# A change to a kernel

A Trainium2 kernel in raw Bass. Each change is traced through the code before it is run; then its result is given, and at the end why.

## The inputs

From the reference program:

~~~python
kernel_name = 'mk_decoder_preln_d1_seqx_r8_14d6cb'
~~~

The reference program's inputs, by name, type and shape:

~~~text
x: float32 [8, 128, 256]
ctx_2048: float32 [8, 128, 256]
L0_attn_W_dq: float32 [256, 128]
L0_attn_W_uq: float32 [128, 224]
L0_attn_W_qr: float32 [128, 32]
L0_attn_W_dkv: float32 [256, 170]
L0_attn_W_ukv: float32 [170, 480]
L0_attn_W_kr: float32 [256, 32]
L0_attn_W_o: float32 [256, 256]
L0_attn_q_ln_w: float32 [128]
L0_attn_q_ln_b: float32 [128]
L0_attn_kv_ln_w: float32 [170]
L0_attn_kv_ln_b: float32 [170]
L0_xattn_Wh: float32 [2, 128, 128]
L0_xattn_wg_w: float32 [256, 256]
L0_xattn_wo_w: float32 [256, 256]
L0_xattn_gn_gamma: float32 [256]
L0_xattn_gn_beta: float32 [256]
L0_ffn_gate_w: float32 [16, 256]
L0_ffn_w_gate_up: float32 [16, 256, 352]
L0_ffn_w_down: float32 [16, 176, 256]
L0_ffn_shared_gate_up: float32 [256, 704]
L0_ffn_shared_down: float32 [352, 256]
~~~

## The kernel

This version passes the check below. Parts that the changes do not touch are left out, as marked.

~~~python
import numpy as np
import concourse.bass as bass
from concourse import mybir
from contextlib import ExitStack
T = 128
B = 8
D = 256
KD = D // 128
H, DH = 16, 16
HN = 14
NOPE = HN * DH
ROPE = (H - HN) * DH
# ... lines 13 to 17 left out
CH = 4
NC = H // CH
HD = 128
XH = D // HD
E = 16
I = 176
# ... lines 24 to 33 left out
C_ID, C_ROPE, C_HEAD, C_DECAY = 0, 128, 128 + 4 * DH, 128 + 4 * DH + 8
C_IOTA = C_DECAY + XH * T
# ... lines 36 to 38 left out
def constants():
# ... lines 40 to 47 left out
    for h in range(XH):
        expo = (p[None, :] - p[:, None]).astype(np.float64)
        decay = np.where(expo <= 0, (1.0 - 2.0 ** (-5.0 - h)) ** expo, 0.0)
        decay = decay / np.sqrt(decay.sum(-1))[None, :] / np.sqrt(float(HD))
        c[:, C_DECAY + h * T:C_DECAY + (h + 1) * T] = decay.T
    c[:, C_IOTA:C_IOTA + E] = np.arange(E)
    return c
def routing_constants():
    c = np.zeros((128, R_N), np.float32)
    p = np.arange(128)[:, None]
    c[:, R_THR:R_THR + B] = 128.0 * np.arange(B)
    c[:, R_LOW:R_LOW + E * E] = (np.arange(E)[None, :] < np.arange(E)[:, None]).reshape(1, -1)
    c[:, R_BLK:R_BLK + BLOCKS] = np.arange(BLOCKS)
    c[:, R_SLOT:R_SLOT + T] = np.arange(T)
    c[:, R_TOK:R_TOK + B] = T * np.arange(B)
    c[:, R_TOK + B:R_TOK + 2 * B] = p + 1
    c[:, R_DUMMY:R_DUMMY + BLOCKS] = DUMMY + T * np.arange(BLOCKS) + p + 1
    return c
def bf16_constants():
# ... lines 67 to 73 stand in the diff
    ctx = ExitStack()
    with ctx:
        def sb(name, shape, dt=f32):
            return ctx.enter_context(nc.sbuf_tensor(name, shape, dt))
        def sem(name):
            return ctx.enter_context(nc.semaphore(name))
        ffn_in = nc.dram_tensor("ffn_in", [B * T, D], f32).ap()
        expert_out = nc.dram_tensor("expert_out", [DUMMY + BLOCKS * T, D], f32).ap()
        tab = sb("tab", [128, C_N])
        wm_s = sb("wm_s", [128, KD, MW])
        idf = tab[:, C_ID:C_ID + 128]
        tabr = wm_s[:].rearrange("p k n -> p (k n)")[:, 0:R_N]
        tabb = sb("tabb", [128, 2 * 128], bf16)
        maskb, trib = (tabb[:, i * 128:(i + 1) * 128] for i in range(2))
        onesb = sb("onesb", [128, 128], bf16)
# ... lines 89 to 94 left out
        wh_s = sb("wh_s", [128, XH, HD])
# ... lines 96 to 104 left out
        qx_s = sb("qx_s", [128, B, 4, T])
        ck_s = sb("ck_s", [128, XH, B, T])
        cv_s = sb("cv_s", [128, B, XH, HD])
        kbd = sb("kbd", [128, 2, 2, 8, T])
        xh = sb("xh", [128, 2, D])
        xT = sb("xT", [128, 2, KD, T])
        lat = sb("lat", [128, 2, QP + KP])
        cqT = sb("cqT", [128, 2, T])
        ckvT = sb("ckvT", [KPH, 2, 2, T])
        qk = sb("qk", [128, 2, 2 * D])
        rope_t = sb("rope_t", [128, 2, 2, 2 * ROPE])
        v_s = sb("v_s", [128, 3, H, DH + 1])
        qkT = sb("qkT", [128, 2, 4, T])
        mx = sb("mx", [128, 2, CH])
        sc_s = sb("sc_s", [128, 2, CH, T])
        pr_s = sb("pr_s", [128, 2, CH, T])
        prT = sb("prT", [128, 2, CH, T])
        rden = sb("rden", [128, 2, H])
        o_s = sb("o_s", [128, 2, D])
# ... lines 124 to 131 stand in the diff
        rs = sb("rs", [128, 2, 2, 1])
        agp = sb("agp", [128, 2, 2, 2, 2])
        vep = sb("vep", [128, 2, 2, 2])
        rsp = sb("rsp", [128, 2, 2, 2])
        ag2 = sb("ag2", [128, 2, 2, 2])
        ve2 = sb("ve2", [128, 2, 2])
        rs2 = sb("rs2", [128, 2, 2])
        LX, LX1 = range(2)
        MIX, FFN = range(2)
        bank = [ctx.enter_context(nc.psum_tensor(f"bank{i}", [128, 512], f32)) for i in range(8)]
# ... lines 142 to 169 stand in the diff
         pool_gated, pe_cross_out, dve_x2_var, pool_x2_rstd, dve_ffn_in, pe_ffn_in_T, act_ffn_in_T,
         pe_logits) = [sem(n) for n in (
            "dve_decayed pe_mix dve_mix_var pool_mix_rstd dve_mix_normed pe_mix_T act_mix_T pool_gated "
            "pe_cross_out dve_x2_var pool_x2_rstd dve_ffn_in pe_ffn_in_T act_ffn_in_T pe_logits").split()]
        act_x2, pe_shared_up = sem("act_x2"), sem("pe_shared_up")
        (dve_logits, act_router_exp, dve_top2, pe_counts, dve_block_experts) = [sem(n) for n in (
            "dve_logits act_router_exp dve_top2 pe_counts dve_block_experts").split()]
        dve_slot_hot, pe_slot_table, dve_rows, dma_ffn_in = [sem(n) for n in "dve_slot_hot pe_slot_table dve_rows dma_ffn_in".split()]
        (pe_shared_gate, act_shared_silu, dve_shared_hidden, pe_shared_T, act_shared_T, pe_shared_down,
         dve_shared_added) = [sem(n) for n in (
            "pe_shared_gate act_shared_silu dve_shared_hidden pe_shared_T act_shared_T pe_shared_down "
            "dve_shared_added").split()]
        dma_gathered = [sem(f"dma_gathered{i}") for i in range(RB)]
        dma_scattered = [sem(f"dma_scattered{i}") for i in range(RB)]
        (pe_block_T, dve_block_T, pe_expert_up, act_expert_silu, dve_hidden, pe_hidden_T, act_hidden_T,
         pe_expert_down, dve_expert_out) = [sem(n) for n in (
            "pe_block_T dve_block_T pe_expert_up act_expert_silu dve_hidden pe_hidden_T act_hidden_T "
            "pe_expert_down dve_expert_out").split()]
        dma_token_outputs = [sem(f"dma_token_outputs{i}") for i in range(B)]
        dve_first_sum, dve_second_sum, dma_out = sem("dve_first_sum"), sem("dve_second_sum"), sem("dma_out")
# ... lines 190 to 194 left out
        prr = [pr_s[:].rearrange("p r h t -> p (r h t)"), 0]
# ... lines 196 to 198 left out
        aT = carve(scr, XH * T).rearrange("p (h t) -> p h t", h=XH)
        atmp = carve(scr, XH * T).rearrange("p (h t) -> p h t", h=XH)
        yh = [xh, xb]
        yT = [xT, bxT]
# ... lines 203 to 206 left out
        xfT = ck_s
# ... lines 208 to 229 left out
        qxr = [qx_s[:].rearrange("p b k t -> p (b k t)"), 0]
        hot = carve(qxr, B * T).bitcast(bf16).rearrange("p (n t) -> p n t", n=2 * B)
        num = carve(qxr, 2 * B * BLOCKS).rearrange("p (n b) -> p n b", n=2 * B)
        num_b = carve(qxr, 2 * B * BLOCKS).bitcast(bf16).rearrange("p (f n b) -> p f n b", f=2, n=2 * B)
        bx = carve(qxr, RB * D).rearrange("p (r n) -> p r n", r=RB)
        yg = [half.rearrange("p (r k d) -> p r k d", r=B // 2, k=2) for half in
              (cv_s[:].rearrange("p b h e -> p (b h e)"), gu_s[:].rearrange("p k e n -> p (k e n)")[:, 0:B * D])]
        yg = [yg[t // (B // 2)][:, t % (B // 2)] for t in range(B)]
        bs = carve(prr, 2 * I).rearrange("p (r n) -> p r n", r=2)
        bh = carve(prr, 2 * I).rearrange("p (r n) -> p r n", r=2)
        bhT = carve(ptr, 4 * T)[0:IH, :].rearrange("p (r k t) -> p r k t", r=2, k=2)
        idx = ptr[0][:, ptr[1]:].bitcast(i32)[:, 0:2 * BLOCKS].rearrange("p (k b) -> p k b", k=2)
        ids = ptr[0][:, ptr[1] + 64:ptr[1] + 64 + 4 * BLOCKS].rearrange("p (k b) -> p k b", k=4)
        def xpart(b):
            return [i for i, (lo, hi) in enumerate(XPARTS) if lo <= b < hi][0]
        block = ctx.enter_context(nc.Block())
# ... lines 246 to 256 stand in the diff
            sp.dma_start(wq_s[:], w_q).then_inc(ld_w_q, 16)
            sp.dma_start(tabb[:], table_b).then_inc(ld_table_b, 16)
            sp.dma_start(wkv_s[:], w_kv.rearrange("(k p) n -> p k n", p=KPH)).then_inc(ld_w_kv, 16)
# ... lines 260 to 266 stand in the diff
            sp.dma_start(gn_s[:], gn.rearrange("(k p) n -> p k n", p=128)).then_inc(ld_wg_wo, 16)
            sp.dma_start(gate_s[:], gate.rearrange("(k p) n -> p k n", p=128)).then_inc(ld_gate, 16)
            sp.dma_start(sgu_s[:], s_gu_d.rearrange("(k p) n -> p k n", p=128)).then_inc(ld_shared, 16)
            for k in range(KD):
                for e in range(0, E, 4):
                    sp.dma_start(gu_s[:, k, e:e + 4, :],
                                 w_gu[e:e + 4, k * 128:(k + 1) * 128, :].rearrange("e p n -> p e n")).then_inc(ld_gate_up, 16)
            for k in range(2):
                for e in range(0, E, 8):
                    sp.dma_start(dn_s[:, k, e:e + 8, :],
                                 w_dn[e:e + 8, k * IH:(k + 1) * IH, :].rearrange("e p n -> p e n")).then_inc(ld_down, 16)
            sp.wait_ge(pe_latents, B)
            sp.dma_start(tabr, table_r).then_inc(ld_table_r, 16)
            sp.wait_ge(pe_scores, NC * B)
            sp.dma_start(sdn_s[:, 0:2, :], s_dn_d[0:256, :].rearrange("(k p) n -> p k n", p=128)).then_inc(ld_shared, 16)
            sp.dma_start(sdn_s[0:SI - 256, 2, :], s_dn_d[256:SI, :]).then_inc(ld_shared, 16)
            for q in range(PAIRS):
                sp.wait_ge(dve_ffn_in, q + 1)
                sp.dma_start(ffn_in[2 * q * T:2 * (q + 1) * T, :].rearrange("(b p) d -> p b d", b=2),
                             x1_s[:, 2 * q:2 * q + 2, :]).then_inc(dma_ffn_in, 16)
            for r in range(RB):
                sp.wait_ge(dma_scattered[r], 16 * len(range(r, BLOCKS, RB)))
            for t in range(B):
                sp.dma_start(yg[t],
                             expert_out[0:SLOTS, :].rearrange("(k b p) d -> b p k d", k=2, b=B)[t]).then_inc(dma_token_outputs[t], 16)
            sp.wait_ge(dma_out, 16 * B)
        @block.gpsimd
        def _(pool):
# ... lines 295 to 304 left out
            def expand(b, g):
                pool.wait_ge(act_qk_T, b + 1)
                if b >= 2:
                    pool.wait_ge(pe_scores, NC * (b - 2) + 2 * (g + 1))
# ... lines 309 to 313 left out
            pool.wait_ge(ld_table, 16)
            tiles = lambda b: 0 <= b < B
            for i in range(-2, B + 2):
                if tiles(i - 2):
                    rsqrt(LX1, i - 2, dve_x1_var, pool_x1_rstd)
                if tiles(i + 2):
                    rsqrt_latent(i + 2)
                if tiles(i + 1):
# ... lines 322 to 324 left out
                if tiles(i + 1):
# ... lines 326 to 329 left out
            def gate_mix(q):
# ... lines 331 to 334 left out
                nc.gpsimd.tensor_tensor(zT[q % 2][:], qx_s[:, 2 * q:2 * q + 2, 0:KD, :].rearrange("p b k t -> p k b t"),
# ... lines 336 to 356 left out
            pool.wait_ge(dma_ffn_in, 16 * PAIRS)
            pool.wait_ge(dve_rows, 1)
            for i in range(BLOCKS + LAG):
                if i < BLOCKS:
                    if i >= RB:
                        pool.wait_ge(pe_block_T, i - RB + 1)
                    pool.indirect_dma_start(bx[:, i % RB, :], None, ffn_in[:],
                                            bass.IndirectOffsetOnAxis(ap=idx[:, 0, i:i + 1], axis=0)).then_inc(dma_gathered[i % RB], 16)
                k = i - LAG
                if k >= 0:
                    pool.wait_ge(dve_expert_out, k + 1)
                    pool.indirect_dma_start(expert_out[:], bass.IndirectOffsetOnAxis(ap=idx[:, 1, k:k + 1], axis=0),
                                            by[:, k % RB, :], None).then_inc(dma_scattered[k % RB], 16)
        @block.tensor
        def _(pe):
# ... lines 372 to 379 stand in the diff
            def front_project(b):
                pe.wait_ge(act_x_T, b + 1)
                if b >= 1:
                    pe.wait_ge(dve_queries, b)
                for k in range(KD):
                    last = mm(bank[4][:, 0:MW], xT[:, b % 2, k, :], wm_s[:, k, :], start=k == 0, stop=k == KD - 1)
                last.then_inc(pe_latents, 1)
            def latent_transpose(b):
                pe.wait_ge(dve_latents_normed, b + 1)
                tr(bank[4][:, 0:T], lat[:, b % 2, 0:QP], idf)
                for k in range(2):
                    last = tr(bank[4][0:KPH, (k + 1) * T:(k + 2) * T],
                              lat[:, b % 2, QP + k * KPH:QP + (k + 1) * KPH], idf)
                last.then_inc(pe_latents_T, 1)
            def keys_values(b):
                pe.wait_ge(act_latents, b + 1)
                if b >= 3:
                    pe.wait_ge(act_attn_T, b - 2)
                for k in range(2):
                    last = mm(bank[3][:, 0:NOPE + D], ckvT[:, b % 2, k, :], wkv_s[:, k, :], start=k == 0, stop=k == 1)
                last.then_inc(pe_keys_values, 1)
                mm(bank[4][:, 0:QW], cqT[:, b % 2, :], wq_s[:], start=True, stop=True).then_inc(pe_queries, 1)
            def qk_transpose(b):
                pe.wait_ge(dve_queries, b + 1)
                pe.wait_ge(act_keys_values, b + 1)
                pe.wait_ge(act_x_T, min(b + 2, B))
                for k in range(4):
                    last = tr(bank[5][:, k * T:(k + 1) * T], qk[:, b % 2, k * 128:(k + 1) * 128], idf)
                last.then_inc(pe_qk_T, 1)
            def scores(n):
                b, c = n // NC, n % NC
                g = c // 2
                if c == 0:
                    pe.wait_ge(act_qk_T, b + 1)
                if c % 2 == 0:
                    pe.wait_ge(pool_keys_spread, 2 * b + g + 1)
                if n >= 2:
                    pe.wait_ge(dve_masked, n - 1)
                h0 = (c % 2) * CH
                o = bank[n % 2][:].rearrange("p (h k) -> p h k", h=CH)
                mm(o, qkT[:, b % 2, g, :], kbd[:, b % 2, g, h0:h0 + CH, :], start=True, stop=True).then_inc(pe_scores, 1)
            def prob_transpose(n):
                pe.wait_ge(act_exp, n + 1)
                if n >= 1:
                    pe.wait_ge(act_probs_T, n)
                for h in range(CH):
                    last = tr(bank[2][:, h * T:(h + 1) * T], pr_s[:, n % 2, h, :], idf)
                last.then_inc(pe_probs_T, 1)
            def weigh_values(n):
                b, c = n // NC, n % NC
                pe.wait_ge(act_probs_T, n + 1)
                if c == 0 and b >= 1:
                    pe.wait_ge(dve_attn_normed, b)
                for h in range(CH):
                    hh = c * CH + h
                    last = mm(bank[6][:, hh * (DH + 1):(hh + 1) * (DH + 1)], prT[:, n % 2, h, :],
                              v_s[:, b % 3, hh, :], start=True, stop=True)
                last.then_inc(pe_weighed, 1)
            def out_bank(b):
                return bank[3] if b < B - 1 else bank[0]
            def out_transpose(b):
                pe.wait_ge(dve_attn_normed, b + 1)
                if 1 <= b < B - 1:
                    pe.wait_ge(act_x1_T, b)
                if b == B - 1:
                    pe.wait_ge(dve_masked, NC * B)
                for k in range(KD):
                    last = tr(out_bank(b)[:, k * T:(k + 1) * T], o_s[:, b % 2, k * 128:(k + 1) * 128], idf)
                last.then_inc(pe_attn_T, 1)
            def out_project(b):
                pe.wait_ge(act_attn_T, b + 1)
                pe.wait_ge(act_keys_values, min(b + 4, B))
                for k in range(KD):
                    last = mm(out_bank(b)[:, 0:D], oT[:, b % 2, k, :], wout_s[:, k, :], start=k == 0, stop=k == KD - 1)
                last.then_inc(pe_attn_out, 1)
            def cross_transpose(b):
                pe.wait_ge(dve_x1_normed, b + 1)
# ... lines 457 to 504 stand in the diff
                if m == KD - 1:
                    last.then_inc(pe_gates, 1)
            def cross_residual(q):
                if q == 0:
                    pe.wait_ge(act_x1_T, B - 1)
                if q >= 2:
                    pe.wait_ge(act_x2, q - 1)
                mm(bank[cross_bank[q % 2]][:], idf, x1_s[:, 2 * q:2 * q + 2, :].rearrange("p b d -> p (b d)"),
                   start=True, stop=False, skip_group_check=True)
            tiles = lambda b: 0 <= b < B
            def attention(n):
                if 0 <= n < NC * B:
                    scores(n)
                if 0 <= n - 2 < NC * B:
                    prob_transpose(n - 2)
                if 0 <= n - 3 < NC * B:
                    weigh_values(n - 3)
            pe.wait_ge(ld_identity, 16)
# ... lines 523 to 542 stand in the diff
                if i == 2:
                    pe.wait_ge(ld_w_out, 16)
                    pe.wait_ge(ld_wg_wo, 48)
                attention(NC * i)
                if tiles(i + 1):
                    keys_values(i + 1)
                if tiles(i + 2):
                    front_transpose(i + 2)
                if i == 0:
                    pe.wait_ge(act_ctx_values, 4)
                attention(NC * i + 1)
                if tiles(i - 2):
                    out_project(i - 2)
                if tiles(i + 2):
                    front_project(i + 2)
                attention(NC * i + 2)
                if tiles(i + 1):
# ... lines 560 to 567 stand in the diff
                if i == B - 2:
                    gates(0, 1)
                if i == B - 1:
                    gates(1, 0)
                if tiles(i - 1):
                    out_transpose(i - 1)
# ... lines 574 to 595 stand in the diff
            def cross_mix(q):
                pe.wait_ge(dve_decayed, 1)
                o = bank[mix_bank[q]][:].rearrange("p (b h e) -> p b h e", b=2, h=XH)
                for h in range(XH):
                    last = mm(o[:, :, h, :], aT[:, h, :], cv_s[:, 2 * q:2 * q + 2, h, :],
                              start=h == 0, stop=h == XH - 1, skip_group_check=True)
                last.then_inc(pe_mix, 1)
            def mix_transpose(q):
                pe.wait_ge(dve_mix_normed, q + 1)
                pe.wait_ge(act_mix_T, q) if q else pe.wait_ge(act_gates, 3)
                for b in range(2):
                    for k in range(KD):
                        last = tr(bank[2][:, (2 * k + b) * T:(2 * k + b + 1) * T],
                                  yh[q % 2][:, b, k * 128:(k + 1) * 128], idf)
                last.then_inc(pe_mix_T, 1)
            def cross_out(q):
                pe.wait_ge(pool_gated, q + 1)
                for b in range(2):
                    for k in range(KD):
                        last = mm(bank[cross_bank[q % 2]][:, b * D:(b + 1) * D], zT[q % 2][:, k, b, :], wo_s[:, k, :],
                                  start=False, stop=b == 1 and k == KD - 1, skip_group_check=True)
                last.then_inc(pe_cross_out, 1)
            def ffn_transpose(q):
# ... lines 619 to 621 left out
                for b in range(2):
                    for k in range(KD):
                        last = tr(bank[4][:, (2 * k + b) * T:(2 * k + b + 1) * T],
                                  x1_s[:, 2 * q + b, k * 128:(k + 1) * 128], idf)
                last.then_inc(pe_ffn_in_T, 1)
            def router(q):
                pe.wait_ge(act_ffn_in_T, q + 1)
                for b in (2 * q, 2 * q + 1):
                    for k in range(KD):
                        last = mm(bank[5][:, b * E:(b + 1) * E], xfT[:, k, b, :], gate_s[:, k, :],
                                  start=k == 0, stop=k == KD - 1)
                last.then_inc(pe_logits, 1)
            def shared_gate(b):
                pe.wait_ge(act_ffn_in_T, b // 2 + 1)
                pe.wait_ge(dve_shared_hidden, b - 1) if b >= 2 else pe.wait_ge(act_x2, (b + 1) * PAIRS // 2)
                for k in range(KD):
                    last = mm(bank[shared_bank[b % 2][0]][:, 0:SI], xfT[:, k, b, :], sgu_s[:, k, 0:SI],
                              start=k == 0, stop=k == KD - 1)
                last.then_inc(pe_shared_gate, 1)
            def shared_up(b):
                for k in range(KD):
                    last = mm(bank[shared_bank[b % 2][1]][:, 0:SI], xfT[:, k, b, :], sgu_s[:, k, SI:2 * SI],
                              start=k == 0, stop=k == KD - 1)
                last.then_inc(pe_shared_up, 1)
            def shared_transpose(b):
                pe.wait_ge(dve_shared_hidden, b + 1)
                pe.wait_ge(act_shared_T, b) if b else pe.wait_ge(act_ffn_in_T, PAIRS)
                for k in range(3):
                    r = min(128, SI - k * 128)
                    last = tr(bank[4][0:r, k * T:(k + 1) * T], sh[:, b % 2, k * 128:k * 128 + r], idf)
                last.then_inc(pe_shared_T, 1)
            def shared_down(b):
# ... lines 654 to 656 left out
                for k in range(3):
                    r = min(128, SI - k * 128)
                    last = mm(bank[0][:, 0:D], shT[0:r, b % 2, k, :], sdn_s[0:r, k, :], start=k == 0, stop=k == 2)
                last.then_inc(pe_shared_down, 1)
            def count_pairs():
# ... lines 662 to 664 left out
                for t in range(B - 1):
                    mm(rank[:, (t + 1) * E:].rearrange("p (t e) -> p t e", e=E), onesb[:],
                       mb[:, t:t + 1, :].to_broadcast([128, B - 1 - t, E]), start=t == 0, stop=False,
                       skip_group_check=True)
                mm(rank, trib, mb[:].rearrange("p t e -> p (t e)"), start=False, stop=True, skip_group_check=True)
                for t in range(B):
                    last = mm(bank[2][:, B * E:(B + 1) * E], onesb[:], mb[:, t, :], start=t == 0, stop=t == B - 1)
                last.then_inc(pe_counts, 1)
            def slot_table():
                pe.wait_ge(dve_slot_hot, 1)
                pe.wait_ge(pool_block_numbers, 1)
                for k in range(2):
                    for t in range(B):
                        for f in range(2):
                            last = mm(bank[5][:, k * BLOCKS:(k + 1) * BLOCKS], hot[:, k * B + t, :],
                                      num_b[:, f, k * B + t, :], start=t == 0 and f == 0, stop=t == B - 1 and f == 1)
                last.then_inc(pe_slot_table, 1)
            def block_transpose(slot, nth, i):
# ... lines 683 to 685 left out
                for k in range(KD):
                    last = tr(bank[6 + slot % 2][:, k * T:(k + 1) * T], bx[:, slot, k * 128:(k + 1) * 128], idf)
                last.then_inc(pe_block_T, 1)
            def hidden_transpose(i, par):
# ... lines 690 to 692 left out
                for k in range(2):
                    last = tr(bank[1][0:IH, k * T:(k + 1) * T], bh[:, par, k * IH:(k + 1) * IH], idf)
                last.then_inc(pe_hidden_T, 1)
            def expert_up(i, par, e):
# ... lines 697 to 699 left out
                for k in range(KD):
                    last = mm(bank[2 + par][:, 0:2 * I], bxT[:, par, k, :], gu_s[:, k, bass.ds(e, 1), :],
                              start=k == 0, stop=k == KD - 1)
                last.then_inc(pe_expert_up, 1)
            def expert_down(i, par, e):
                pe.wait_ge(act_hidden_T, i + 1)
                for k in range(2):
                    last = mm(bank[4 + par][:, 0:D], bhT[:, par, k, :], dn_s[:, k, bass.ds(e, 1), :],
# ... lines 708 to 714 left out
            def step(i, j, nth):
# ... lines 716 to 721 left out
            pe.wait_ge(ld_gate, 16)
# ... lines 723 to 774 left out
            with pe.Fori(0, FULL) as nth:
                for j in range(RB):
                    step(nth * RB + (j + 2), j, nth)
            for i in range(RB * FULL + 2, BLOCKS - 1):
                step(i, i - 2 - RB * FULL, FULL)
# ... lines 780 to 798 left out
        def _(act):
            copy = lambda o, i: nc.scalar.activation(o, i, ACT.Copy)
            def exps(n):
# ... lines 802 to 804 left out
                for h in range(CH):
                    last = nc.scalar.activation(pr_s[:, n % 2, h, :], sc_s[:, n % 2, h, :], ACT.Exp,
                                                bias=mx[:, n % 2, h:h + 1])
                last.then_inc(act_exp, 1)
            def kv_out(b):
# ... lines 810 to 812 left out
                if b >= 3:
                    act.wait_ge(pe_weighed, NC * (b - 2))
                copy(qk[:, b % 2, D:D + NOPE], bank[3][:, 0:NOPE])
                copy(v_s[:, b % 3, :, 0:DH], bank[3][:, NOPE:NOPE + D].rearrange("p (h d) -> p h d", h=H)).then_inc(act_keys_values, 1)
            def ot_out(b):
                act.wait_ge(pe_attn_T, b + 1)
                if b >= 2:
                    act.wait_ge(pe_attn_out, b - 1)
                copy(oT[:, b % 2, :, :].rearrange("p k t -> p (k t)"), bank[3 if b < B - 1 else 0][:, 0:D]).then_inc(act_attn_T, 1)
            def xT_out(b):
                act.wait_ge(pe_x_T, b + 1)
                if b >= 2:
                    act.wait_ge(pe_latents, b - 1)
                copy(xT[:, b % 2, :, :].rearrange("p k t -> p (k t)"), bank[5][:, 0:D]).then_inc(act_x_T, 1)
            def qkT_out(b):
                act.wait_ge(pe_qk_T, b + 1)
                if b >= 2:
                    act.wait_ge(pe_scores, NC * (b - 1))
                    act.wait_ge(pool_keys_spread, 2 * (b - 1))
                copy(qkT[:, b % 2, :, :].rearrange("p k t -> p (k t)"), bank[5][:, 0:4 * T]).then_inc(act_qk_T, 1)
            def prT_out(n):
                act.wait_ge(pe_probs_T, n + 1)
                if n >= 2:
                    act.wait_ge(pe_weighed, n - 1)
                copy(prT[:, n % 2, :, :].rearrange("p k t -> p (k t)"), bank[2][:]).then_inc(act_probs_T, 1)
            def x1T_out(b):
# ... lines 839 to 851 stand in the diff
                act.wait_ge(pe_latents_T, b + 1)
                if b >= 2:
                    act.wait_ge(pe_queries, b - 1)
                nc.scalar.activation(cqT[:, b % 2, :], bank[4][:, 0:T], ACT.Identity, scale=lnq_s[:, 0:1], bias=lnq_s[:, 1:2])
                for k in range(2):
# ... lines 857 to 878 stand in the diff
                    prT_out(n - 2)
# ... lines 880 to 897 stand in the diff
                    kv_out(i + 1)
                if tiles(i + 2):
                    xT_out(i + 2)
                attention(NC * i + 1)
                attention(NC * i + 2)
                if tiles(i + 1):
                    qkT_out(i + 1)
                if tiles(i - 2):
                    x1T_out(i - 2)
                if i >= 0:
                    prT_out(NC * i + 1)
                if tiles(i - 1):
                    ot_out(i - 1)
                if tiles(i + 2):
                    latents_out(i + 2)
# ... lines 913 to 929 stand in the diff
                if q >= 2:
                    act.wait_ge(pool_gated, q - 1)
                for k in range(KD):
                    last = nc.scalar.activation(yT[q % 2][:, k, :, :].rearrange("p b t -> p (b t)"),
                                                bank[2][:, 2 * k * T:2 * (k + 1) * T],
                                                ACT.Identity, scale=gn_s[:, k, 0:1], bias=gn_s[:, k, 1:2])
                last.then_inc(act_mix_T, 1)
            def xfT_out(q):
                act.wait_ge(pe_ffn_in_T, q + 1)
                copy(xfT[:, :, 2 * q:2 * q + 2, :], bank[4][:].rearrange("p (k b t) -> p k b t", k=KD, b=2)).then_inc(act_ffn_in_T, 1)
            def x2_out(q):
                act.wait_ge(pe_cross_out, q + 1)
                copy(x_s[:, 2 * q:2 * q + 2, :].rearrange("p b d -> p (b d)"), bank[cross_bank[q % 2]][:]).then_inc(act_x2, 1)
            def shared_silu(b):
                act.wait_ge(pe_shared_gate, b + 1)
# ... lines 945 to 947 left out
            def shT_out(b):
# ... lines 949 to 951 left out
                copy(shT[:, b % 2, 0:2, :].rearrange("p k t -> p (k t)"), bank[4][:, 0:2 * T])
                copy(shT[0:SI - 256, b % 2, 2, :], bank[4][0:SI - 256, 2 * T:3 * T]).then_inc(act_shared_T, 1)
# ... lines 954 to 980 left out
            def hT_out(i, par, first=False):
# ... lines 982 to 984 left out
                copy(bhT[:, par, :, :].rearrange("p k t -> p (k t)"), bank[1][0:IH, 0:2 * T]).then_inc(act_hidden_T, 1)
# ... lines 986 to 1005 left out
        def _(dve):
# ... lines 1007 to 1026 left out
            def mask_max(n):
                s = bank[n % 2][:].rearrange("p (h k) -> p h k", h=CH)
                dve.wait_ge(pe_scores, n + 1)
                if n >= 2:
                    dve.wait_ge(act_exp, n - 1)
                V.scalar_tensor_tensor(sc_s[:, n % 2, :, :], s, DH ** -0.5, maskb.unsqueeze(1).to_broadcast([128, CH, T]),
                                       ALU.mult, ALU.add).then_inc(dve_masked, 1)
                dve.wait_ge(dve_masked, n + 1)
# ... lines 1035 to 1061 left out
            def out_normalize(b):
                o = bank[6][:, 0:H * (DH + 1)].rearrange("p (h d) -> p h d", h=H)
                dve.wait_ge(pe_weighed, NC * (b + 1))
                link(V.reciprocal(rden[:, b % 2, :], o[:, :, DH]))
                if b >= 2:
                    dve.wait_ge(pe_attn_T, b - 1)
                V.tensor_tensor(o_s[:, b % 2, :].rearrange("p (h d) -> p h d", h=H), o[:, :, 0:DH],
                                rden[:, b % 2, :].unsqueeze(2).to_broadcast([128, H, DH]), ALU.mult).then_inc(dve_attn_normed, 1)
            def residual_attention(b):
                dve.wait_ge(pe_attn_out, b + 1)
# ... lines 1072 to 1074 left out
            def x1_normalize(b):
                dve.wait_ge(pool_x1_rstd, b + 1)
                if b >= 2:
                    dve.wait_ge(pe_x1_T, b - 1)
# ... lines 1079 to 1082 left out
            dve.wait_ge(ld_table, 16)
            dve.wait_ge(ld_table_b, 16)
            tiles = lambda b: 0 <= b < B
            def chunk(n):
                if 0 <= n < NC * B:
                    mask_max(n)
            for i in range(-2, B):
                chunk(NC * i)
                if 0 < i + 2 < B:
                    x_normalize(i + 2)
                if tiles(i + 1):
                    q_out(i + 1)
                chunk(NC * i + 1)
                if tiles(i - 2):
                    residual_attention(i - 2)
                    x1_normalize(i - 2)
                chunk(NC * i + 2)
                if tiles(i + 2):
                    latent_variance(i + 2)
                if tiles(i - 1):
                    out_normalize(i - 1)
                if tiles(i + 2):
                    latent_normalize(i + 2)
                chunk(NC * i + 3)
# ... lines 1107 to 1113 left out
            dve.wait_ge(pe_cross_scores, B)
            link(V.tensor_tensor(atmp, bank[7][:, 0:XH * T].rearrange("p (h t) -> p h t", h=XH),
                                 tab[:, C_DECAY:C_DECAY + XH * T].rearrange("p (h t) -> p h t", h=XH), ALU.mult))
# ... lines 1117 to 1243 left out
            def bT_out(i, par, first=False):
# ... lines 1245 to 1247 left out
                V.tensor_copy(bxT[:, par, :, :].rearrange("p k t -> p (k t)"), bank[6 + par][:, 0:D]).then_inc(dve_block_T, 1)
# ... lines 1249 to 1286 left out
                    shared_add(EARLY + 1)
                    dve.wait_ge(dve_shared_added, B)
                for k in range(2):
                    for u in (t, t + 1):
                        dve.wait_ge(dve_first_sum, u + 1) if k else dve.wait_ge(dma_token_outputs[u], 16)
                        V.scalar_tensor_tensor(x_s[:, u, :], yg[u][:, k, :], top_w[k][:, u:u + 1], x_s[:, u, :],
                                               ALU.mult, ALU.add).then_inc(dve_second_sum if k else dve_first_sum, 1)
def kernel(**inputs):
    import numpy as _np
    import concourse.bacc as _bacc
    from concourse import mybir as _mybir
    from concourse.bass_utils import run_bass_kernel_spmd as _run
    g = {k: _np.asarray(v) for k, v in inputs.items()}
    def swapped(w):
        return w.reshape(w.shape[0], -1, 2, DH // 2)[:, :, ::-1, :].reshape(w.shape)
# ... lines 1302 to 1308 stand in the diff
        "w_m": _np.concatenate([g[a + "W_dq"], g[a + "W_dkv"], g[a + "W_kr"], swapped(g[a + "W_kr"])], 1),
        "w_q": _np.concatenate([g[a + "W_uq"], g[a + "W_qr"], swapped(g[a + "W_qr"])], 1),
        "w_kv": g[a + "W_ukv"],
        "w_out": g[a + "W_o"].T,
# ... lines 1313 to 1318 stand in the diff
        "gate": g["L0_ffn_gate_w"].T,
        "w_gu": g["L0_ffn_w_gate_up"],
        "w_dn": g["L0_ffn_w_down"],
        "s_gu_d": g["L0_ffn_shared_gate_up"],
        "s_dn_d": g["L0_ffn_shared_down"],
    }
    nc = _bacc.Bacc("TRN2", target_bir_lowering=False, num_devices=1)
    feed, args = {}, []
    for name, v in arrays.items():
        v = _np.ascontiguousarray(v)
        feed[f"in_{name}"] = v
        args.append(nc.dram_tensor(f"in_{name}", v.shape, _mybir.dt.from_np(v.dtype), kind="ExternalInput").ap())
    args.append(nc.dram_tensor("out_0", (B, T, D), _mybir.dt.float32, kind="ExternalOutput").ap())
    decoder_layer(nc, *args)
    r = _run(nc, [feed], core_ids=[0])
    return r.results[0]["out_0"]
~~~

## The check

Each version is built for the chip and then run in the instruction-level simulator with its race detector on. The run must end, and the outputs must be finite and agree with the reference within bounds. A version can fail by a data race, a semaphore race, a deadlock, NaN or inf, wrong values, a read of memory that it has not written, or a refusal by the build. The simulator fills memory that was never written with NaN and refuses most reads of bytes that still belong to an earlier tile.

## Change 1, to the kernel above

~~~diff
--- before.py
+++ after.py
@@ -67,7 +67,7 @@
     p = np.arange(128)
     c = np.concatenate([np.where(p[None, :] <= p[:, None], 0.0, MASKED), p[:, None] < p[None, :]], 1)
     return c.astype(mybir.dt.np(mybir.dt.bfloat16))
-def decoder_layer(nc, x, ctx_in, table, table_b, table_r, w_m, w_q, w_kv, w_out, ln_q, ln_kv, wh, wg, wo, gn,
+def decoder_layer(nc, x, ctx_in, table, table_b, table_r, w_m, w_q, w_kv, w_out, ln_q, ln_kv, wh, wh_t, wg, wo, gn,
                   gate, w_gu, w_dn, s_gu_d, s_dn_d, out):
     f32, bf16, i32 = mybir.dt.float32, mybir.dt.bfloat16, mybir.dt.int32
     ALU, ACT, AX = mybir.AluOpType, mybir.ActivationFunctionType, mybir.AxisListType
@@ -124,8 +124,8 @@
         oT = sb("oT", [128, 2, KD, T])
         xb = sb("xb", [128, 2, D])
         bxT = sb("bxT", [128, 2, KD, T])
-        cs = qx_s[:].rearrange("p b k t -> p (b k t)")[:, 0:B * D].rearrange("p (b d) -> p b d", b=B)
-        cT = pr_s[:].rearrange("p r h t -> p (r h t)").rearrange("p (h j t) -> p h j t", h=XH, j=4)
+        cT = qx_s[:].rearrange("p b k t -> p (b k t)")[:, 0:B * D].rearrange("p (h b t) -> p h b t", h=XH, b=B)
+        wht_s, whm_s = bxT[:, 0], bxT[:, 1]
         st = sb("st", [128, 2, 6])
         ag = sb("ag", [128, 2, 2, 2])
         ve = sb("ve", [128, 2, 2, 1])
@@ -142,28 +142,28 @@
         NX = 3
         XPARTS = [(0, 1), (1, 3), (3, 8)]
         ld_x = [sem(f"ld_x{i}") for i in range(NX)]
-        (ld_table, ld_table_b, ld_w_m, ld_w_q, ld_w_kv, ld_ln, ld_w_out, ld_ctx0, ld_ctx1, ld_wh,
+        (ld_table, ld_table_b, ld_w_m, ld_w_q, ld_w_kv, ld_ln, ld_w_out, ld_ctx0, ld_ctx1, ld_wh, ld_wh_t,
          ld_wg_wo, ld_gate, ld_shared, ld_gate_up, ld_down) = [sem(n) for n in (
-            "ld_table ld_table_b ld_w_m ld_w_q ld_w_kv ld_ln ld_w_out ld_ctx0 ld_ctx1 ld_wh ld_wg_wo ld_gate "
+            "ld_table ld_table_b ld_w_m ld_w_q ld_w_kv ld_ln ld_w_out ld_ctx0 ld_ctx1 ld_wh ld_wh_t ld_wg_wo ld_gate "
             "ld_shared ld_gate_up ld_down").split()]
         ld_table_r, ld_identity = sem("ld_table_r"), sem("ld_identity")
         dve_block_hot, pool_block_numbers = sem("dve_block_hot"), sem("pool_block_numbers")
         set_ones, set_pool = sem("set_ones"), sem("set_pool")
         (pe_x_T, pe_latents, pe_latents_T, pe_keys_values, pe_queries, pe_qk_T, pe_scores, pe_probs_T,
-         pe_weighed, pe_attn_T, pe_attn_out, pe_x1_T, pe_cross_queries, pe_cross_scores) = [sem(n) for n in (
+         pe_weighed, pe_attn_T, pe_attn_out, pe_x1_T, pe_cross_scores) = [sem(n) for n in (
             "pe_x_T pe_latents pe_latents_T pe_keys_values pe_queries pe_qk_T pe_scores pe_probs_T pe_weighed "
-            "pe_attn_T pe_attn_out pe_x1_T pe_cross_queries pe_cross_scores").split()]
+            "pe_attn_T pe_attn_out pe_x1_T pe_cross_scores").split()]
         pe_gates, act_gates = sem("pe_gates"), sem("act_gates")
-        pe_ctx_T, pe_ctx_keys, pe_ctx_values = sem("pe_ctx_T"), sem("pe_ctx_keys"), sem("pe_ctx_values")
+        pe_wh_square, pe_ctx_keys, pe_ctx_values = sem("pe_wh_square"), sem("pe_ctx_keys"), sem("pe_ctx_values")
         chain = sem("chain")
         (dve_x_var, dve_x_normed, dve_queries, dve_masked, dve_row_max, dve_x1, dve_x1_var,
          dve_x1_normed, dve_latents_var, dve_latents_normed, dve_attn_normed) = [sem(n) for n in (
             "dve_x_var dve_x_normed dve_queries dve_masked dve_row_max dve_x1 dve_x1_var dve_x1_normed "
             "dve_latents_var dve_latents_normed dve_attn_normed").split()]
         (act_exp, act_keys_values, act_attn_T, act_x_T, act_qk_T, act_probs_T, act_x1_T,
-         act_cross_queries, act_latents, act_ctx_T, act_ctx_keys, act_ctx_values) = [sem(n) for n in (
-            "act_exp act_keys_values act_attn_T act_x_T act_qk_T act_probs_T act_x1_T act_cross_queries "
-            "act_latents act_ctx_T act_ctx_keys act_ctx_values").split()]
+         act_latents, act_wh_square, act_ctx_keys, act_ctx_values) = [sem(n) for n in (
+            "act_exp act_keys_values act_attn_T act_x_T act_qk_T act_probs_T act_x1_T "
+            "act_latents act_wh_square act_ctx_keys act_ctx_values").split()]
         (pool_x_rstd, pool_latents_rstd, pool_x1_rstd, pool_keys_spread) = [sem(n) for n in (
             "pool_x_rstd pool_latents_rstd pool_x1_rstd pool_keys_spread").split()]
         (dve_decayed, pe_mix, dve_mix_var, pool_mix_rstd, dve_mix_normed, pe_mix_T, act_mix_T,
@@ -246,11 +246,11 @@
         @block.sync
         def _(sp):
             xv = x.rearrange("b p d -> p b d")
-            cv = ctx_in.rearrange("b p d -> p b d")
             sp.dma_start(x_s[:, 0:1, :], xv[:, 0:1, :]).then_inc(ld_x[0], 16)
             sp.dma_start(tab[:, C_ID:C_ID + 128], table[:, C_ID:C_ID + 128]).then_inc(ld_identity, 16)
             sp.dma_start(wm_s[:], w_m.rearrange("(k p) n -> p k n", p=128)).then_inc(ld_w_m, 16)
-            sp.dma_start(cs[:, 0:4, :], cv[:, 0:4, :]).then_inc(ld_ctx0, 16)
+            sp.dma_start(wht_s, wh_t.rearrange("h p n -> p h n")).then_inc(ld_wh_t, 16)
+            sp.dma_start(cT[:, :, 0:4, :], ctx_in[:, :, 0:4, :]).then_inc(ld_ctx0, 16)
             sp.dma_start(wh_s[:], wh.rearrange("h p n -> p h n")).then_inc(ld_wh, 16)
             sp.dma_start(tab[:, C_ROPE:], table[:, C_ROPE:]).then_inc(ld_table, 16)
             sp.dma_start(x_s[:, 1:3, :], xv[:, 1:3, :]).then_inc(ld_x[1], 16)
@@ -260,7 +260,7 @@
             sp.dma_start(lnq_s[:], ln_q).then_inc(ld_ln, 16)
             sp.dma_start(lnkv_s[:], ln_kv.rearrange("(k p) n -> p k n", p=KPH)).then_inc(ld_ln, 16)
             sp.dma_start(x_s[:, 3:8, :], xv[:, 3:8, :]).then_inc(ld_x[2], 16)
-            sp.dma_start(cs[:, 4:8, :], cv[:, 4:8, :]).then_inc(ld_ctx1, 16)
+            sp.dma_start(cT[:, :, 4:8, :], ctx_in[:, :, 4:8, :]).then_inc(ld_ctx1, 16)
             sp.dma_start(wout_s[:], w_out.rearrange("(k p) n -> p k n", p=128)).then_inc(ld_w_out, 16)
             sp.dma_start(wg_s[:], wg.rearrange("(k p) n -> p k n", p=128)).then_inc(ld_wg_wo, 16)
             sp.dma_start(wo_s[:], wo.rearrange("(k p) n -> p k n", p=128)).then_inc(ld_wg_wo, 16)
@@ -372,8 +372,6 @@
             mm, tr = nc.tensor.matmul, nc.tensor.transpose
             def front_transpose(b):
                 pe.wait_ge(dve_x_normed, b + 1)
-                if b >= 5:
-                    pe.wait_ge(act_cross_queries, b - 4)
                 for k in range(KD):
                     last = tr(bank[5][:, k * T:(k + 1) * T], xh[:, b % 2, k * 128:(k + 1) * 128], idf)
                 last.then_inc(pe_x_T, 1)
@@ -457,48 +455,39 @@
                 for k in range(KD):
                     last = tr(out_bank(b)[:, k * T:(k + 1) * T], xb[:, b % 2, k * 128:(k + 1) * 128], idf)
                 last.then_inc(pe_x1_T, 1)
-            def cross_queries(b):
+            def cross_scores(b):
                 pe.wait_ge(act_x1_T, b + 1)
-                pe.wait_ge(act_qk_T, min(b + 4, B))
-                if b == B - 1:
-                    pe.wait_ge(dve_masked, NC * B)
                 for h in range(XH):
-                    last = mm(bank[5 if b < B - 1 else 1][:, h * T:(h + 1) * T], wh_s[:, h, :], qx_s[:, b, XH + h, :],
-                              start=True, stop=True)
-                last.then_inc(pe_cross_queries, 1)
-            def cross_scores(b):
-                pe.wait_ge(act_cross_queries, b + 1)
-                for h in range(XH):
-                    last = mm(bank[7][:, h * T:(h + 1) * T], ck_s[:, h, b, :], qx_s[:, b, h, :],
+                    last = mm(bank[7][:, h * T:(h + 1) * T], ck_s[:, h, b, :], qx_s[:, b, XH + h, :],
                               start=b == 0 and h == 0, stop=b == B - 1, skip_group_check=True)
                 last.then_inc(pe_cross_scores, 1)
-            def ctx_part(g, step):
-                if step == 0:
-                    pe.wait_ge((ld_ctx0, ld_ctx1)[g], 16)
+            def wh_square():
+                pe.wait_ge(ld_wh_t, 16)
+                for h in range(XH):
+                    last = mm(bank[6][:, h * HD:(h + 1) * HD], wht_s[:, h, :], wht_s[:, h, :], start=True, stop=True)
+                last.then_inc(pe_wh_square, 1)
+            def ctx_keys(g):
+                pe.wait_ge((ld_ctx0, ld_ctx1)[g], 16)
+                pe.wait_ge(act_wh_square, 1)
+                for h in range(XH):
+                    if g:
+                        pe.wait_ge(act_ctx_values, 2)
+                    mm(bank[h][:].rearrange("p (j t) -> p j t", j=4), whm_s[:, h, :], cT[:, h, 4 * g:4 * g + 4, :],
+                       start=True, stop=True).then_inc(pe_ctx_keys, 1)
+            def ctx_values(g):
+                pe.wait_ge(ld_wh, 16)
+                pe.wait_ge(act_ctx_keys, XH * (g + 1))
+                for j in range(4):
                     for h in range(XH):
-                        for j in range(4):
-                            last = tr(bank[6 + h][:, j * T:(j + 1) * T], cs[:, 4 * g + j, h * HD:(h + 1) * HD], idf)
-                        last.then_inc(pe_ctx_T, 1)
-                if step == 1:
-                    pe.wait_ge(ld_wh, 16)
-                    for h in range(XH):
-                        pe.wait_ge(act_ctx_T, XH * g + h + 1)
-                        if g:
-                            pe.wait_ge(act_ctx_values, 2)
-                        mm(bank[h][:], wh_s[:, h, :], cT[:, h, :, :], start=True, stop=True).then_inc(pe_ctx_keys, 1)
-                if step == 2:
-                    pe.wait_ge(act_ctx_keys, XH * (g + 1))
-                    for j in range(4):
-                        for h in range(XH):
-                            last = mm(bank[1 + j // 2][:, (j % 2) * D + h * HD:(j % 2) * D + (h + 1) * HD],
-                                      cT[:, h, j, :], wh_s[:, h, :], start=True, stop=True)
-                        if j % 2:
-                            last.then_inc(pe_ctx_values, 1)
+                        last = mm(bank[1 + j // 2][:, (j % 2) * D + h * HD:(j % 2) * D + (h + 1) * HD],
+                                  cT[:, h, 4 * g + j, :], wh_s[:, h, :], start=True, stop=True)
+                    if j % 2:
+                        last.then_inc(pe_ctx_values, 1)
             def gates(q, m):
                 if q < 2 and m == 0:
                     pe.wait_ge(act_gates, 1) if q else pe.wait_ge(dve_queries, B)
                 if q == 3 and m == 0:
-                    pe.wait_ge(act_cross_queries, B - 1)
+                    pe.wait_ge(act_qk_T, B)
                 for k in range(KD):
                     last = mm(bank[gate_bank[q]][:, 2 * m * T:2 * (m + 1) * T], wg_s[:, k, m * 128:(m + 1) * 128],
                               qx_s[:, 2 * q:2 * q + 2, XH + k, :], start=k == 0, stop=k == KD - 1)
@@ -523,20 +512,19 @@
             front_transpose(0)
             pe.wait_ge(ld_w_m, 16)
             front_project(0)
-            ctx_part(0, 0)
-            ctx_part(0, 1)
+            wh_square()
+            ctx_keys(0)
             latent_transpose(0)
-            ctx_part(0, 2)
+            ctx_values(0)
             pe.wait_ge(ld_w_q, 16)
             pe.wait_ge(ld_w_kv, 16)
             front_transpose(1)
             keys_values(0)
-            ctx_part(1, 0)
             front_project(1)
             qk_transpose(0)
-            ctx_part(1, 1)
+            ctx_keys(1)
             latent_transpose(1)
-            ctx_part(1, 2)
+            ctx_values(1)
             pe.wait_ge(ld_table_b, 16)
             pe.wait_ge(act_ctx_keys, 4)
             for i in range(B):
@@ -560,8 +548,6 @@
                     qk_transpose(i + 1)
                 if tiles(i - 2):
                     cross_transpose(i - 2)
-                if tiles(i - 3):
-                    cross_scores(i - 3)
                 if i == B - 2:
                     gates(0, 0)
                 attention(NC * i + 3)
@@ -574,22 +560,19 @@
                 if tiles(i + 2):
                     latent_transpose(i + 2)
                 if tiles(i - 2):
-                    cross_queries(i - 2)
+                    cross_scores(i - 2)
             out_project(B - 2)
             attention(NC * B)
             attention(NC * B + 1)
             attention(NC * B + 2)
-            cross_scores(B - 3)
             cross_transpose(B - 2)
             gates(1, 1)
             out_transpose(B - 1)
-            cross_queries(B - 2)
             out_project(B - 1)
             cross_scores(B - 2)
             gates(2, 0)
             gates(2, 1)
             cross_transpose(B - 1)
-            cross_queries(B - 1)
             gates(3, 0)
             cross_scores(B - 1)
             cross_residual(0)
@@ -839,13 +822,8 @@
                 act.wait_ge(pe_x1_T, b + 1)
                 copy(qx_s[:, b, XH:XH + KD, :].rearrange("p k t -> p (k t)"),
                      bank[3 if b < B - 1 else 0][:, 0:D]).then_inc(act_x1_T, 1)
-            def queries_out(b):
-                act.wait_ge(pe_cross_queries, b + 1)
-                copy(qx_s[:, b, 0:XH, :].rearrange("p k t -> p (k t)"),
-                     bank[5 if b < B - 1 else 1][:, 0:XH * T]).then_inc(act_cross_queries, 1)
             def gates_out(q):
                 act.wait_ge(pe_gates, q + 1)
-                act.wait_ge(pe_cross_scores, 2 * (q + 1))
                 nc.scalar.activation(qx_s[:, 2 * q:2 * q + 2, 0:KD, :], bank[gate_bank[q]][:].rearrange("p (k b t) -> p b k t", k=KD, b=2),
                                      ACT.Relu).then_inc(act_gates, 1)
             def latents_out(b):
@@ -857,22 +835,18 @@
                     last = nc.scalar.activation(ckvT[:, b % 2, k, :], bank[4][0:KPH, (k + 1) * T:(k + 2) * T],
                                                 ACT.Identity, scale=lnkv_s[:, k, 0:1], bias=lnkv_s[:, k, 1:2])
                 last.then_inc(act_latents, 1)
-            def ctx_out(g, step):
-                if step == 0:
-                    for h in range(XH):
-                        act.wait_ge(pe_ctx_T, XH * g + h + 1)
-                        if g:
-                            act.wait_ge(pe_ctx_values, 2)
-                        copy(cT[:, h, :, :].rearrange("p j t -> p (j t)"), bank[6 + h][:]).then_inc(act_ctx_T, 1)
-                if step == 1:
-                    for h in range(XH):
-                        act.wait_ge(pe_ctx_keys, XH * g + h + 1)
-                        copy(ck_s[:, h, 4 * g:4 * g + 4, :].rearrange("p j t -> p (j t)"), bank[h][:]).then_inc(act_ctx_keys, 1)
-                if step == 2:
-                    for j in range(2):
-                        act.wait_ge(pe_ctx_values, 2 * g + j + 1)
-                        copy(cv_s[:, 4 * g + 2 * j:4 * g + 2 * j + 2, :, :].rearrange("p j h t -> p (j h t)"),
-                             bank[1 + j][:]).then_inc(act_ctx_values, 1)
+            def wh_square_out():
+                act.wait_ge(pe_wh_square, 1)
+                copy(whm_s.rearrange("p h n -> p (h n)"), bank[6][:, 0:XH * HD]).then_inc(act_wh_square, 1)
+            def ctx_keys_out(g):
+                for h in range(XH):
+                    act.wait_ge(pe_ctx_keys, XH * g + h + 1)
+                    copy(ck_s[:, h, 4 * g:4 * g + 4, :].rearrange("p j t -> p (j t)"), bank[h][:]).then_inc(act_ctx_keys, 1)
+            def ctx_values_out(g):
+                for j in range(2):
+                    act.wait_ge(pe_ctx_values, 2 * g + j + 1)
+                    copy(cv_s[:, 4 * g + 2 * j:4 * g + 2 * j + 2, :, :].rearrange("p j h t -> p (j h t)"),
+                         bank[1 + j][:]).then_inc(act_ctx_values, 1)
             tiles = lambda b: 0 <= b < B
             def attention(n):
                 if 0 <= n - 2 < NC * B:
@@ -880,18 +854,17 @@
                 if 0 <= n < NC * B:
                     exps(n)
             xT_out(0)
-            ctx_out(0, 0)
-            ctx_out(0, 1)
+            wh_square_out()
+            ctx_keys_out(0)
             act.wait_ge(ld_ln, 32)
             latents_out(0)
-            ctx_out(0, 2)
+            ctx_values_out(0)
             xT_out(1)
             kv_out(0)
-            ctx_out(1, 0)
             qkT_out(0)
-            ctx_out(1, 1)
+            ctx_keys_out(1)
             latents_out(1)
-            ctx_out(1, 2)
+            ctx_values_out(1)
             for i in range(B):
                 attention(NC * i)
                 if tiles(i + 1):
@@ -913,17 +886,13 @@
                 exps(NC * i + 3)
                 if i == B - 2:
                     gates_out(0)
-                if tiles(i - 2):
-                    queries_out(i - 2)
             attention(NC * B)
             attention(NC * B + 1)
             x1T_out(B - 2)
             gates_out(1)
             ot_out(B - 1)
-            queries_out(B - 2)
             gates_out(2)
             x1T_out(B - 1)
-            queries_out(B - 1)
             gates_out(3)
             def yT_out(q):
                 act.wait_ge(pe_mix_T, q + 1)
@@ -1302,7 +1271,7 @@
     a = "L0_attn_"
     arrays = {
         "x": g["x"],
-        "ctx_in": g["ctx_2048"],
+        "ctx_in": g["ctx_2048"].reshape(B, T, XH, HD).transpose(3, 2, 0, 1),
         "table": constants(),
         "table_b": bf16_constants(),
         "table_r": routing_constants(),
@@ -1313,6 +1282,7 @@
         "ln_q": _np.stack([g[a + "q_ln_w"], g[a + "q_ln_b"]], 1),
         "ln_kv": _np.stack([g[a + "kv_ln_w"], g[a + "kv_ln_b"]], 1),
         "wh": g["L0_xattn_Wh"],
+        "wh_t": g["L0_xattn_Wh"].transpose(0, 2, 1),
         "wg": g["L0_xattn_wg_w"],
         "wo": g["L0_xattn_wo_w"],
         "gn": _np.stack([g["L0_xattn_gn_gamma"], g["L0_xattn_gn_beta"]], 1),
~~~

### Trace

1. The diff in order.
   - The signature and `arrays` gain `wh_t`, and `ctx_in` becomes `[HD, XH, B, T]`.
   - `cT` moves from `pr_s` to the first 2048 floats of `qx_s`, where `cs` was. `wht_s` and `whm_s` are the two halves of `bxT`.
   - Semaphores `ld_wh_t`, `pe_wh_square` and `act_wh_square` are added. The cross-query and context-transpose semaphores go.
   - The sync queue loads `wht_s` and `cT`.
   - `front_transpose` loses a wait on bank 5.
   - `cross_queries` is removed, with its waits on `act_x1_T`, `act_qk_T` and `dve_masked`. `cross_scores` now reads `qx_s[:, b, XH + h, :]` directly.
   - `wh_square` (bank 6), `ctx_keys` (banks 0, 1) and `ctx_values` (banks 1, 2) replace `ctx_part`.
   - `gates` with q == 3 waits on `act_qk_T` instead of `act_cross_queries`.
   - The tail calls and the ACT order change. `gates_out` loses its `pe_cross_scores` wait.

2. Does the algebra hold? `wht_s[:, h]` is Wh^T with the output index on partitions. By the matmul rule lhsT.T @ rhs, `wh_square` gives Wh Wh^T, a symmetric 128x128 matrix. `ctx_keys` then gives Wh Wh^T c, and `cross_scores` gives c^T Wh Wh^T x, the old product regrouped. The host transpose (3, 2, 0, 1) puts d on partitions, then h, b, t, which matches `cT`. For values, lhsT `cT[:, h, 4 * g + j, :]` against `wh_s[:, h, :]` gives c Wh. The values agree.

3. Who writes the new operands? `wht_s` comes from the sync DMA, and PE waits `ld_wh_t` 16. `whm_s` comes from `wh_square_out`, and `ctx_keys` waits `act_wh_square` 1. `cT` tiles 0-3 are covered by `ld_ctx0` 16 and tiles 4-7 by `ld_ctx1` 16. `cT` spans 2 x 8 x 128 = 2048 floats, which is `qx_s` tiles 0 to 3 of 8. Each `wh_square` output has 128 columns, within one bank. These close by their waits.

4. Bank reuse at the start. `ctx_keys(0)` fills banks 0 and 1. `ctx_values(0)` waits `act_ctx_keys` 2 before overwriting bank 1. `ctx_keys(1)` waits `act_ctx_values` 2, and `ctx_values(1)` waits `act_ctx_keys` 4. Scores wait `act_ctx_keys` 4 before the loop, and `act_ctx_values` 4 comes before attention(1). Bank 6 is read out before `act_wh_square` 1, which PE has met before `weigh_values(0)`. No overlap is left there.

5. Could the new order deadlock? PE runs `wh_square`, `ctx_keys(0)`, `latent_transpose(0)`, `ctx_values(0)`. ACT runs `wh_square_out`, `ctx_keys_out(0)`, `latents_out(0)`, `ctx_values_out(0)`. For g = 1 the two lists also match, with `qkT_out(0)` before `ctx_keys_out(1)` as `qk_transpose(0)` is before `ctx_keys(1)`. No cycle.

6. Bank 5 without the removed wait. At i = 4, `front_transpose(6)` follows `scores(16)`, which waits `act_qk_T` 5, so the read-out of `qk_transpose(4)` is over. `qk_transpose(5)` waits `act_x_T` 7. At i = 0, `scores(0)` waits `act_qk_T` 1. Cross queries no longer use the bank, so the removed wait is not needed.

7. `x1T_out(0)` overwrites part of `cT` in `qx_s` tile 0. It waits `pe_x1_T` 1, issued after every context matmul on PE, whose matmuls complete in program order by the Trainium skill's TensorE page. `gates_out` writes slots 0:2 while `cross_scores` reads slots 2:4, so losing `pe_cross_scores` costs nothing.

8. The `gates` reads, with the waits that left with `cross_queries`. `gates(q, m)` reads `qx_s[:, 2 * q:2 * q + 2, XH + k, :]`.
   - q = 0 at i = 6 needs `act_x1_T` 2. `cross_scores(3)` at i = 5 waited 4. Good.
   - q = 1 needs 4. Met.
   - q = 2 needs 6. `cross_scores(B - 2)` waits 7 just before. Good. `out_project(B - 1)` also waits `act_attn_T` 8, which ACT gives after `gates_out(1)`.
   - q = 3 reads tiles 6 and 7, so it needs `act_x1_T` 8.

9. Is 8 reached before `gates(3, 0)`? The tail is now `gates(2, 1)`, `cross_transpose(B - 1)`, `gates(3, 0)`, `cross_scores(B - 1)`. `cross_transpose(7)` waits `dve_x1_normed` 8, transposes into bank 0 and increments `pe_x1_T` to 8. `gates(3, 0)` then waits only `pe.wait_ge(act_qk_T, B)`, met back in the loop by `scores(28)`. The wait for 8 used to sit in `cross_queries(B - 1)`, between the two. It now sits in `cross_scores(B - 1)`, after `gates(3, 0)`.

10. The writer is `x1T_out(7)` on ACT: `copy(qx_s[:, b, XH:XH + KD, :]...)` after `pe_x1_T` 8. It may begin when the transposes end, exactly as PE starts `gates(3, 0)`. The write of `qx_s[:, 7, 2:4, :]` and the PE read of the same bytes have no semaphore between them in either direction. `gates_out(3)` comes later and does not help. `cT` never reached tile 7, so the early read could also meet unwritten NaN bytes.

11. `gates(3, 0)` on bank 5 itself is fine if that is its bank (`gate_bank` is left out), since `act_qk_T` 8 covers `qk_transpose(7)`.

12. Weighing: the layout, algebra and opening schedule hold. The missing `act_x1_T` 8 ahead of `gates(3, 0)` is an unordered read and write on every schedule. NaN or an unwritten read is the secondary way the same fault could appear. The forecast is a data race on `qx_s` tile 7 between PE and ACT.

Verdict before the run: it fails with a data race (chance of passing: 4 in 100).

### Result

The version failed with a data race.

~~~text
RaceCondition: Single-core race (core 0)
WRITE(qx_s) without proper synchronization with prior op READ(qx_s) which is PE instruction #497, but this WRITE is only synchronized with PE instructions through #496.
Prior Instruction I-1279 :  PE Matmult wait:S[act_qk_T]>=8 out=[dt.float32@bank5_set:[[512, 128], [1, 256]]] in=[dt.float32@qx_s_set+3328:[[4096, 128], [512, 2], [1, 128]], dt.float32@wg_s_set:[[512, 128], [1, 128]]] start_tensor_calc=True stop_tensor_calc=False tile_size=(128, 128) tile_position=(0, 0) 
Current Instruction I-2401 : ACT Activation wait:S[pe_x1_T]>=8 out=[dt.float32@qx_s_set+3840:[[4096, 128], [1, 256]]] in=[dt.float32@bank0_set:[[512, 128], [1, 256]], 0, 1, 0] func=ActivationFunctionType.Copy  update:S[act_x1_T]++1
~~~

## Trying a fix

Steps 9 and 10 found this fault: the reader I-1279 is `gates(3, 0)` at qx_s+3328 with only `act_qk_T` 8, and the writer I-2401 is `x1T_out(7)` at +3840. The reader must wait for `act_x1_T` 8.

~~~diff
--- before.py
+++ after.py
@@ -489,4 +489,5 @@
                 if q == 3 and m == 0:
                     pe.wait_ge(act_qk_T, B)
+                    pe.wait_ge(act_x1_T, B)
                 for k in range(KD):
                     last = mm(bank[gate_bank[q]][:, 2 * m * T:2 * (m + 1) * T], wg_s[:, k, m * 128:(m + 1) * 128],
~~~

The new wait puts every matmul of `gates(3, 0)` after the ACT copy into tile 7. It cannot form a cycle: `x1T_out(7)` needs `pe_x1_T` 8 and the earlier `gates_out(2)`, whose PE increments are both issued before the wait. The count of 8 is reached exactly by the eight `x1T_out` calls. The remaining risk is a second fault hidden behind this one, in left-out bank tables or later reuse, and it looks small. Chance of passing: 90 in 100.

The patched version passed the check.

The run confirms that one wait cures the fault and brings no deadlock; the patched version was not run on a chip. It orders `gates(3, 0)` after `x1T_out(7)`, as the data requires, and keeps all of change 1. It gives up only the overlap of those two, which was the race itself. The same wait in `cross_scores(B - 1)` is now met already. The printed lines show no other place to mend.

## Why change 1 failed

The deciding rule comes from the Trainium skill's architecture page: the engines run in parallel, and only semaphores order them. Before the change, `cross_queries(B - 1)` stood between `cross_transpose(B - 1)` and `gates(3, 0)`, and its `act_x1_T` wait also covered the gate's read. A chip would be exposed too: the gate could read tile 7 before `x1` arrives there. Not run.

The trace in hindsight. The forecast was right. Steps 9 and 10 decided it, and they hold. Step 11 rested on the left-out `gate_bank`; the message shows bank 5 as the output of this matmul. The algebra, start-up and bank-5 findings of steps 2 to 6 are consistent with the pass of the patched version, which differs from the failing one by a single wait. Step 10's further doubt, that the early read could meet unwritten bytes, stays unsettled, since the run stopped at the race. The patched version does not have that fault, because `act_x1_T` 8 now comes before the read.

To carry over. When a removed stage carried a producer wait, list every later read or write on that engine that relied on it, and check that each is still ordered after the producer, by a wait for at least the count that it needs or through other semaphores, the last tile in the tail included.
